# A change to a kernel

A Trainium2 kernel in raw Bass. Each change is traced through the code before it is run; then its result is given, and at the end why.

## The inputs

From the reference program:

~~~python
kernel_name = 'mk_seq_postln_d1_jaxref_r2_9bd3cb'
~~~

The reference program's inputs, by name, type and shape:

~~~text
L0_attn_x: float32 [4, 2048, 512]
L0_attn_band_importance: float32 [1, 1024]
L0_attn_Wq: float32 [512, 512]
L0_attn_bq: float32 [512]
L0_attn_Wk: float32 [512, 512]
L0_attn_bk: float32 [512]
L0_attn_Wv: float32 [512, 512]
L0_attn_bv: float32 [512]
L0_attn_Wo: float32 [512, 512]
L0_attn_bo: float32 [512]
L0_attn_gamma: float32 [512]
L0_attn_beta: float32 [512]
L0_ffn_weight: float32 [512, 512]
~~~

## The kernel

This version passes the check below. Parts that the changes do not touch are left out, as marked.

~~~python
from contextlib import ExitStack
import numpy as np
import concourse.bass as bass
from concourse import mybir
ALU = mybir.AluOpType
ACT = mybir.ActivationFunctionType
AX = mybir.AxisListType
F32 = mybir.dt.float32
F32R = mybir.dt.float32r
BF16 = mybir.dt.bfloat16
P = 128
NB, L, D = 4, 2048, 512
NH, HD = 16, 32
LBAND = 1024
TOPK = 3
HG = 4
NG = NH // HG
NS = NB * NG
IC = D // P
QB = 512
NQB = L // QB
NKC = L // P
UNITS = HG * (QB // P) * NQB
SCALE = 1.0 / float(np.sqrt(HD))
LN_EPS = 1e-5
MASKED = -2.0 ** 80
# ... lines 27 to 50 stand in the diff
def pair_steps(eng, step):
    step(0, 0, True, False)
    step(1, 1, True, True)
    with eng.Fori(0, (NPAIR - 2) // 2) as i:
        for par in range(2):
# ... lines 56 to 62 stand in the diff
            return ctx.enter_context(nc.sbuf_tensor(name, shape, dt))
# ... lines 64 to 74 stand in the diff
        wq = sb("wq", [P, IC, P])
        bias = sb("bias", [P, 3 * NG])
        hi = sb("hi", [P, 2, QB], F32R)
        lo = sb("lo", [P, 2, QB], F32R)
        umax = sb("umax", [P, UNITS // NQB, NQB])
        negm = sb("negm", [P, HG * NQB])
        msplit = sb("msplit", [P, 2 * HG * NQB])
        mhi = sb("mhi", [P, HG * NQB], F32R)
        mrow = sb("mrow", [2 * HG * NQB, P], F32R)
        ident = sb("ident", [P, P])
        identb = sb("identb", [P, P], BF16)
        ones = sb("ones", [P, P])
        hadm = sb("hadm", [P, P])
        ternT = sb("ternT", [P, IC, D], BF16)
        wscale = sb("wscale", [P, D])
        small = sb("small", [P, 64])
        band_buf = vst[0:1].rearrange("p a c d -> p (a c d)")[:, 0:2 * (LBAND + 8)].rearrange("p (a n) -> p a n", a=2)
        stats = sb("stats", [P, 2 * TPG, 6])
        mv = sb("mv", [P, 2 * TPG, 2])
        lnv = sb("lnv", [P, 2 * TPG, 4])
        qsc = sb("qsc", [P, TPG, 4])
        rows = prob[:].rearrange("p a b c -> p (a b) c")
# ... lines 97 to 99 left out
        tR = [[rows[:, 8 + 2 * i + t, :] for t in range(2)] for i in range(2)]
        tC = [hi[:, t, :].bitcast(F32) for t in range(2)]
# ... lines 102 to 115 stand in the diff
        band_row = rows[0:1, 8:10, :].rearrange("p a n -> p (a n)")
        band_all = band_buf[0:1, 0, :]
# ... lines 118 to 124 stand in the diff
        had_ld = sem("had_ld")
        bias_ld = sem("bias_ld")
        mask_ld = sem("mask_ld")
        wkv_ld = sem("wkv_ld")
# ... lines 129 to 135 stand in the diff
        c_st = sem("c_st")
        stk_ones = sem("stk_ones")
# ... lines 138 to 144 left out
        tern_c = sem("tern_c")
        kproj = sem("kproj")
        vproj = sem("vproj")
        qproj = sem("qproj")
        k_hi = sem("k_hi")
        k_lo = sem("k_lo")
        v_cp = sem("v_cp")
        q_hi = sem("q_hi")
        q_lo = sem("q_lo")
        msc = sem("msc")
        mred = sem("mred")
# ... lines 156 to 158 left out
        mcp = sem("mcp")
        sc = sem("sc")
        ex = sem("ex")
# ... lines 162 to 168 stand in the diff
        c_xb = sem("c_xb")
        c_xg = sem("c_xg")
# ... lines 171 to 187 left out
        k_stk = [sem("k_stk0"), sem("k_stk1")]
        xk_ld = [sem("xk_ld0"), sem("xk_ld1")]
        c_ldc = [sem(f"c_ldc{t}") for t in range(TPG)]
        c_ldx = [sem(f"c_ldx{t}") for t in range(TPG)]
# ... lines 192 to 249 stand in the diff
                        .then_inc(c_ldc[t], 16)
                def load_rows(k, t):
                    sp.dma_start(tX[t], x[bass.ds(b * L + k * (TPG * P) + t * P, P), :]).then_inc(c_ldx[t], 16)
# ... lines 253 to 260 left out
                def store(k, par, former=True):
                    if former:
                        sp.wait_ge(c_st, (b * NPAIR + k) * (TPG * 16))
                    for t in range(TPG):
                        sp.wait_ge(c_o, (b * NPAIR + k) * TPG + t + 1)
                        sp.dma_start(out[bass.ds(b * L + k * (TPG * P) + t * P, P), :], tA[par][t]).then_inc(c_st, 16)
# ... lines 267 to 280 left out
                wait_alone(sp, c_st, (b + 1) * (NPAIR * TPG * 16), passed)
            sp.dma_start(rows[0:1, 8:10, :], band.rearrange("a (b n) -> a b n", b=2)).then_inc(band_ld, 16)
            sp.dma_start(rows[:, 0:4, :], w_ffn.rearrange("(c p) n -> p c n", p=P)).then_inc(wf_ld, 16)
            load_w(wkv[:, 0], 1, 0).then_inc(wkv_ld, 16)
            load_w(wkv[:, 1], 2, 0).then_inc(wkv_ld, 16)
            load_w(wq[:], 0, 0).then_inc(wq_ld, 16)
            sp.dma_start(bias[:], bqkv).then_inc(bias_ld, 16)
            load_x(xk[:, 0], 0, 0).then_inc(xk_ld[0], 16)
            load_x(xk[:, 1], 0, 1).then_inc(xk_ld[1], 16)
            load_x(xq[:], 0, 0).then_inc(xq_ld, 16)
            sp.dma_start(hadm[:], had).then_inc(had_ld, 16)
            sp.sem_inc(cst, 16)
            sp.wait_ge(stk_ones, 4)
# ... lines 294 to 423 stand in the diff
                    def output_projection(t):
                        pe.wait_ge(c_ldc[t], (g + 1) * 16)
                        if tail:
                            pe.wait_ge(c_n1, g * TPG)
                        for h in range(NG):
                            mm = nc.tensor.matmul(ps_wo[t], tC[t][:, h * P:(h + 1) * P], wo_sb[:, h, :],
                                                  start=h == 0, stop=h == NG - 1)
                        mm.then_inc(c_wo, 1)
                    if head:
                        output_projection(0)
                    if tail:
                        for t in range(TPG):
                            pe.wait_ge(c_w, (g - 1) * TPG + t + 1)
                            for c in range(IC):
                                mm = nc.tensor.transpose(ps_t[t][:, c * P:(c + 1) * P], w[t][:, c * P:(c + 1) * P], ident[:])
                            mm.then_inc(c_wt, 1)
                            pe.wait_ge(c_wtc, (g - 1) * TPG + t + 1)
                            for c in range(IC):
                                mm = nc.tensor.matmul(ps_h[t][:, c * P:(c + 1) * P], a[t][:, c * P:(c + 1) * P], hadm[:],
                                                      start=True, stop=True)
                            mm.then_inc(c_h, 1)
                    if head:
                        output_projection(1)
                    if tail:
                        for t in range(TPG):
                            pe.wait_ge(c_q, (g - 1) * TPG + t + 1)
                            for c in range(IC):
                                mm = nc.tensor.transpose(ps_t[t].bitcast(BF16)[:, c * P:(c + 1) * P],
                                                         a[t].bitcast(BF16)[:, c * P:(c + 1) * P], identb[:])
                            mm.then_inc(c_qt, 1)
                        for t in range(TPG):
                            pe.wait_ge(c_qtc, (g - 1) * TPG + t + 1)
                            for c in range(IC):
                                mm = nc.tensor.matmul(ps_h[t], w[t].bitcast(BF16)[:, c * P:(c + 1) * P], ternT[:, c, :],
                                                      start=c == 0, stop=c == IC - 1)
                            mm.then_inc(c_ffn, 1)
                pair_steps(pe, step)
            pe.wait_ge(idf, 5)
# ... lines 462 to 531 stand in the diff
                    a, w = tA[1 - par], tW[1 - par]
                    former = (g - 1) * TPG
# ... lines 534 to 537 left out
                    if tail:
                        for t in range(TPG):
                            if not head:
                                act.wait_ge(c_st, (former - TPG) * 16)
                            act.wait_ge(c_wt, former + t + 1)
                            nc.scalar.activation(a[t], ps_t[t], ACT.Copy).then_inc(c_wtc, 1)
                        for t in range(TPG):
                            act.wait_ge(c_q1, former + t + 1)
                            act.wait_ge(c_h, former + t + 1)
                            nc.scalar.activation(a[t].bitcast(BF16)[:, 0:D], w[t], ACT.Copy, bias=-MAGIC).then_inc(c_q, 1)
                    if head:
                        roots(chain + 1, slice(0, TPG))
                    if tail:
                        for t in range(TPG):
                            act.wait_ge(c_qt, former + t + 1)
                            act.wait_ge(c_q, former + t + 1)
                            nc.scalar.activation(w[t].bitcast(BF16)[:, 0:D], ps_t[t].bitcast(BF16)[:, 0:D],
                                                 ACT.Copy).then_inc(c_qtc, 1)
                    roots(chain + 1 + head, slice(0 if head else TPG, 2 * TPG if tail else TPG))
                pair_steps(act, step)
            act.sem_inc(oz_cp, 1)
# ... lines 559 to 603 stand in the diff
                nc.vector.tensor_copy(mhi[:], negm[:]).then_inc(mstep, 1)
# ... lines 605 to 617 stand in the diff
                    g = b * NPAIR + k
# ... lines 619 to 622 left out
                    steps = [0]
                    def mark(ins):
                        steps[0] += 1
                        ins.then_inc(c_dve, 1)
                        return steps[0]
                    def own(k):
                        dve.wait_ge(c_dve, base + k)
                    def statistics(col, src):
                        k = mark(nc.vector.bn_stats(stats[:, col, :], src))
                        wait_alone(dve, c_dve, base + k, passed)
                        return mark(nc.vector.bn_aggr(mv[:, col, :], stats[:, col, :]))
                    def inverse_roots(last, number, cols):
                        own(last)
                        nc.vector.tensor_scalar(lnv[:, cols, 0], mv[:, cols, 1], LN_EPS, None, ALU.add).then_inc(c_ve, 1)
# ... lines 637 to 652 left out
                    if tail:
# ... lines 654 to 662 left out
                        for t in range(TPG):
                            own(mark(nc.vector.tensor_scalar(w0[t], ps_h[t], qsc[:, t, 2:3], 7.0, ALU.mult, ALU.min)))
                            nc.vector.tensor_scalar(w0[t], w0[t], -8.0, MAGIC, ALU.max, ALU.add).then_inc(c_q1, 1)
# ... lines 666 to 683 left out
                    if head:
                        for t in range(TPG):
                            normal(t, r[t]).then_inc(c_x1, 1)
                        for t in range(TPG):
                            dve.wait_ge(c_x1, g * TPG + t + 1)
                            a, s, half = r[t], tS[t], D // 2
# ... lines 690 to 707 left out
            nc.vector.tensor_reduce(band_s[:, 0:1], band_row, AX.X, ALU.max, negate=True).then_inc(band_mx, 1)
# ... lines 709 to 715 left out
            nc.vector.tensor_scalar(qmask[:, 0:LBAND], band_all2[:, 0:LBAND], FOUND, MASKED, ALU.is_equal, ALU.mult)\
                .then_inc(mask_ok, 1)
            dve.wait_ge(wf_ld, 16)
            step(nc.vector.tensor_reduce(small[:, 0:IC], wf, AX.X, ALU.add, apply_absolute_value=True))
            step(nc.vector.tensor_scalar(small[:, 0:IC], small[:, 0:IC], 1.0 / D, 1e-5, ALU.mult, ALU.max))
            step(nc.vector.tensor_scalar(small[:, 4:4 + IC], small[:, 0:IC], 0.5, None, ALU.mult))
            step(nc.vector.tensor_scalar(small[:, 8:8 + IC], small[:, 0:IC], -0.5, None, ALU.mult))
            dve.wait_ge(idf, 5)
            for oc in range(IC):
                step(nc.vector.tensor_scalar(neg, wf[:, oc], small[:, 8 + oc:9 + oc], None, ALU.is_lt))
                step(nc.vector.scalar_tensor_tensor(out=ternb[:, oc], in0=wf[:, oc], scalar=small[:, 4 + oc:5 + oc], in1=neg,
                                                    op0=ALU.is_gt, op1=ALU.subtract))
                ins = nc.vector.tensor_scalar(diag[:, oc * P:(oc + 1) * P], ident[:], small[:, oc:oc + 1], None, ALU.mult)
                if oc < IC - 1:
                    step(ins)
# ... lines 731 to 766 stand in the diff
                wait_alone(pool, c_par, (b + 1) * 64, passed)
                def add_bias(k, t, par):
                    pool.wait_ge(c_ldx[t], (b * NPAIR + k + 1) * 16)
                    nc.gpsimd.tensor_tensor(tR[par][t], tX[t], bob, ALU.add).then_inc(c_xb, 1)
                def add_beta(k, t):
                    pool.wait_ge(c_xb, (b * NPAIR + k) * TPG + t + 1)
                    nc.gpsimd.tensor_tensor(tS[t], tX[t], bet, ALU.add).then_inc(c_xg, 1)
                def step(k, par, more=True):
                    g = b * NPAIR + k
                    for t in range(TPG):
                        pool.wait_ge(c_n1, g * TPG + t + 1)
                        pool.wait_ge(c_xg, g * TPG + t + 1)
                        nc.gpsimd.tensor_tensor(tR[par][t], tR[par][t], gam, ALU.mult).then_inc(c_ng, 1)
# ... lines 780 to 791 left out
                with pool.Fori(0, (NPAIR - 2) // 2) as i:
# ... lines 793 to 801 left out
            pool.wait_ge(idf, 4)
# ... lines 803 to 821 stand in the diff
           L0_attn_Wo, L0_attn_bo, L0_attn_gamma, L0_attn_beta, L0_ffn_weight):
# ... lines 823 to 825 left out
    x = np.asarray(L0_attn_x).reshape(NB * L, D)
# ... lines 827 to 829 left out
    def interleave(a):
        return a.reshape(-1, NG, HG, HD).transpose(0, 1, 3, 2).reshape(a.shape)
    wq, wk, wv = (np.asarray(w).T for w in (L0_attn_Wq, L0_attn_Wk, L0_attn_Wv))
    bq, bk, bv = (np.asarray(v) for v in (L0_attn_bq, L0_attn_bk, L0_attn_bv))
    arrays = {
        "x": x,
        "xT": x.T,
# ... lines 837 to 852 left out
~~~

## The check

Each version is built for the chip and then run in the instruction-level simulator with its race detector on. The run must end, and the outputs must be finite and agree with the reference within bounds. A version can fail by a data race, a semaphore race, a deadlock, NaN or inf, wrong values, a read of memory that it has not written, or a refusal by the build. The simulator fills memory that was never written with NaN and refuses most reads of bytes that still belong to an earlier tile. The race detector takes semaphore waits and drains, with what follows from them, as order. Queue order serves between TensorE's matmuls and transposes, except in the row-tile case below; on another engine it does not order a compute instruction's write after an earlier compute instruction's read, whatever the distance. It also counts as data races, when nothing orders them, two engines on one PSUM bank and 32-partition quadrant, reads included; two matmuls from different row tiles of one tiling mode into one bank and quadrant; and two Pool instructions in which different Q7 cores both read or both write the same 16 partitions, the cores being counted from each operand's start partition. A wait on an engine's compute instruction covers its earlier compute instructions. Most reads of SBUF or PSUM bytes last written under another tensor's name are refused, padding included.

## Change 1, to the kernel above

~~~diff
--- before.py
+++ after.py
@@ -27,24 +27,32 @@
 MAGIC = 1.5 * 2.0 ** 23
 RMASK, RM0, RSTACK, RALL = 96, 97, 97, 99
 PAD, FOUND = -5.0, -7.0
-NPB = 4
+NPB = 6
 NSTK = 3 * 16
-POOL_CHUNKS = [0, 1, 2, 4, 5, 7, 8, 10, 11]
-NADD = len(POOL_CHUNKS) - 1
-ADD_OF = {c: max(i - 1, 0) for i, c in enumerate(POOL_CHUNKS)}
-PE_FIRST = next(c for c in range(NKC) if c not in POOL_CHUNKS)
-FIRST_UNITS = 1
+NBLK = NG * NQB
+NSB, NMB = 3, 3
+PE_SUMS = [2, 5, 8, 11, 14, 15]
+POOL_SUMS = [c for c in range(NKC) if c not in PE_SUMS]
+NADD = len(POOL_SUMS) - 1
+ADD_OF = {c: max(i - 1, 0) for i, c in enumerate(POOL_SUMS)}
+UNIT_CHUNKS = range(1, 14)
 TPG = 2
 NPAIR = L // P // TPG
 CHAINS = 2 * NPAIR + 1
 D_FIRST, D_BOTH, D_LAST = 28, 42, 19
 D_BATCH = D_FIRST + (NPAIR - 1) * D_BOTH + D_LAST
-def unit_steps():
-    places = [(c, i) for c in range(FIRST_UNITS, NKC - 1) for i in ((0, 1, 2, 2) if c in POOL_CHUNKS else (0, 1, 1, 2, 2, 3))]
-    steps = {}
+def unit_places():
+    places = {c: [[], [], [], []] for c in range(NKC)}
     for u in range(UNITS):
-        steps.setdefault(places[u * len(places) // UNITS], []).append(u)
-    return steps
+        c, k = divmod(u * 5 * len(UNIT_CHUNKS) // UNITS, 5)
+        places[UNIT_CHUNKS[c]][min(k, 3)].append(u)
+    return places
+def former_chunk(c):
+    if c >= NPB:
+        return c - NPB, False
+    return max(k for k in range(NKC) if k % NPB == c), True
+def block_of(eng, b, i):
+    return eng.Fori(b * NBLK + i, b * NBLK + i + 1)
 def wait_alone(eng, sem, value, passed):
     eng.wait_ge(sem, value)
     eng.sem_inc(passed, 1)
@@ -56,7 +64,7 @@
             step(i * 2 + (2 + par), par, True, True)
     step(NPAIR, 0, False, True)
 def build(nc, x, xT, wT, bqkv, woT, w_ffn, band, gamma, beta, bo, had, out):
-    units_at = unit_steps()
+    units_at = unit_places()
     ctxT = nc.dram_tensor("ctxT_dram", (NS, P, L), F32, kind="Internal").ap()
     with ExitStack() as ctx:
         def sb(name, shape, dt=F32):
@@ -64,11 +72,12 @@
         def sem(name):
             return ctx.enter_context(nc.semaphore(name))
         kst = [sb(f"kst{i}", [P, HG, L], F32R) for i in range(2)]
-        qcur = sb("qcur", [P, NQB, HG, QB], F32R)
-        qnew = sb("qnew", [P, HG, QB], F32R)
+        qst = [sb(f"qst{i}", [P, HG, QB], F32R) for i in range(2)]
         vst = sb("vst", [P, 2, NKC, P])
         prob = sb("prob", [P, NPB, HG, QB])
         acc = sb("acc", [P, HG, QB])
+        obuf = sb("obuf", [P, QB])
+        zinv = sb("zinv", [P, QB])
         xk = sb("xk", [P, 2, IC, QB])
         xq = sb("xq", [P, IC, QB])
         wkv = sb("wkv", [P, 2, IC, P])
@@ -102,14 +111,14 @@
         tX = [lo[:, t, :].bitcast(F32) for t in range(2)]
         wo_sb = vst[:, 1].rearrange("p c d -> p (c d)").rearrange("p (g n) -> p g n", g=IC)
         gam, bet, bob = acc[:, 0, :], acc[:, 1, :], acc[:, 2, :]
-        ps_s = ctx.enter_context(nc.psum_tensor("ps_s", [P, HG, QB], F32))
+        ps_s = ctx.enter_context(nc.psum_tensor("ps_s", [P, NSB, QB], F32))
         ps_o = ctx.enter_context(nc.psum_tensor("ps_o", [P, QB], F32))
         ps_z = ctx.enter_context(nc.psum_tensor("ps_z", [P, QB], F32))
-        ps_m = ctx.enter_context(nc.psum_tensor("ps_m", [P, 2, QB], F32))
+        ps_m = ctx.enter_context(nc.psum_tensor("ps_m", [P, NMB, QB], F32))
         ps_wo = [ps_s[:, t, :] for t in range(2)]
-        ps_h = [ps_s[:, 2 + t, :] for t in range(2)]
+        ps_h = [ps_s[:, 2, :], ps_m[:, 2, :]]
         ps_t = [ps_o[:, :], ps_z[:, :]]
-        zbuf, obuf = (prob[:, (NKC - 1) % NPB, h, :] for h in (2, 3))
+        ps_tern = [ps_s[:, 0, :], ps_s[:, 1, :], ps_s[:, 2, :], ps_m[:, 2, :]]
         wf = rows[:, 0:4, :]
         ternb = rows[:, 4:6, :].rearrange("p a n -> p (a n)").bitcast(BF16).rearrange("p (c n) -> p c n", c=IC)
         neg, diag = rows[:, 6, :], rows[:, 7, :]
@@ -118,7 +127,7 @@
         band_e, band_e_pad = band_all[:, 0:LBAND], band_all[:, LBAND:]
         band_all2 = band_buf[0:1, 1, :]
         band_s = small[0:1, 16:32]
-        qmask = qnew[0:1].rearrange("p h x -> p (h x)")
+        qmask = qst[0][0:1].rearrange("p h x -> p (h x)")
         passed = sem("passed")
         band_ld = sem("band_ld")
         wf_ld = sem("wf_ld")
@@ -129,7 +138,6 @@
         wq_ld = sem("wq_ld")
         xq_ld = sem("xq_ld")
         q_stk = sem("q_stk")
-        q_copy = sem("q_copy")
         q_cur = sem("q_cur")
         cst = sem("cst")
         c_par = sem("c_par")
@@ -162,7 +170,7 @@
         pv = sem("pv")
         padd = sem("padd")
         zdone = sem("zdone")
-        zinv = sem("zinv")
+        zrec = sem("zrec")
         oz_cp = sem("oz_cp")
         cnorm = sem("cnorm")
         cbias = sem("cbias")
@@ -192,58 +200,56 @@
         block = ctx.enter_context(nc.Block())
         @block.sync
         def _(sp):
-            def load_x(dst, stage, blk):
-                b = (stage >> 2) & (NB - 1)
-                return sp.dma_start(dst, xT.rearrange("(c p) t -> p c t", p=P)[:, :, bass.ds(b * L + blk * QB, QB)])
-            def load_w(dst, which, stage):
-                g = stage & (NG - 1)
-                return sp.dma_start(dst, wT[which].rearrange("(c p) n -> p c n", p=P)[:, :, bass.ds(g * P, P)])
+            def batch_of(b, blk):
+                return b if blk < NBLK else (b + 1) & (NB - 1)
+            def load_x(dst, batch, blk):
+                return sp.dma_start(dst, xT.rearrange("(c p) t -> p c t", p=P)[:, :, bass.ds(batch * L + blk * QB, QB)])
+            def load_w(dst, which, g):
+                return sp.dma_start(dst, wT[which].rearrange("(c p) n -> p c n", p=P)[:, :, g * P:(g + 1) * P])
             def stack(dst, parts, done):
                 for r, part in enumerate(parts):
                     sp.dma_start(dst[HD * r:HD * r + HD].bitcast(F32), part.bitcast(F32)).then_inc(done, 16)
-            def keys(stage, par):
+            def keys(stage, b, s):
+                par = s % 2
                 for t in range(NQB):
                     wait_alone(sp, vproj, stage * NQB + t + 1, passed)
                     if t < 2:
-                        load_x(xk[:, t], stage, t + 2).then_inc(xk_ld[t], 16)
+                        load_x(xk[:, t], batch_of(b, s * NQB), t + 2).then_inc(xk_ld[t], 16)
                     else:
-                        load_x(xk[:, t - 2], stage + 1, t - 2).then_inc(xk_ld[t - 2], 16)
+                        load_x(xk[:, t - 2], batch_of(b, (s + 1) * NQB), t - 2).then_inc(xk_ld[t - 2], 16)
                     sp.wait_ge(k_hi, stage * NQB + t + 1)
                     sp.wait_ge(k_lo, stage * NQB + t + 1)
                     stack(kst[par][:, :, t * QB:(t + 1) * QB], (hi[:, t % 2], lo[:, t % 2], hi[:, t % 2]),
                           k_stk[t % 2])
-                load_w(wkv[:, 0], 1, stage + 1).then_inc(wkv_ld, 16)
-                load_w(wkv[:, 1], 2, stage + 1).then_inc(wkv_ld, 16)
-            def queries(f):
+                load_w(wkv[:, 0], 1, (s + 1) % NG).then_inc(wkv_ld, 16)
+                load_w(wkv[:, 1], 2, (s + 1) % NG).then_inc(wkv_ld, 16)
+            def queries(f, b, k):
                 sp.wait_ge(q_hi, f + 1)
                 sp.wait_ge(q_lo, f + 1)
-                stack(qnew[:], (hi[:, 0], hi[:, 0], lo[:, 0]), q_stk)
-                load_x(xq[:], (f + 1) >> 2, (f + 1) & 3).then_inc(xq_ld, 16)
-                load_w(wq[:], 0, (f + 1) >> 2).then_inc(wq_ld, 16)
-            def copy(f, j):
-                sp.wait_ge(q_stk, (f + 1) * NSTK)
-                sp.dma_start(qcur[0:RMASK, bass.ds(j, 1)].rearrange("p a h x -> p (a h x)").bitcast(F32),
-                             qnew[0:RMASK].rearrange("p h x -> p (h x)").bitcast(F32)).then_inc(q_copy, 16)
-                wait_alone(sp, q_copy, (f + 1) * 16, passed)
-            def maxima(f, j):
+                stack(qst[k % 2], (hi[:, 0], hi[:, 0], lo[:, 0]), q_stk)
+                load_x(xq[:], batch_of(b, k + 1), (k + 1) % NQB).then_inc(xq_ld, 16)
+                load_w(wq[:], 0, (k + 1) // NQB % NG).then_inc(wq_ld, 16)
+            def maxima(f, k):
                 sp.wait_ge(mcp, f + 1)
                 for r in range(2):
-                    row = qcur[RM0 + r:RM0 + r + 1, bass.ds(j, 1)].rearrange("p a h x -> p (a h x)")
+                    row = qst[k % 2][RM0 + r:RM0 + r + 1].rearrange("p h x -> p (h x)")
                     sp.dma_start(row.bitcast(F32), mrow[HG * NQB * r:HG * NQB * (r + 1), :].bitcast(F32)).then_inc(q_cur, 16)
-            def store_context(n, stage, j):
-                wait_alone(sp, cbias, n + 1, passed)
-                sp.dma_start(ctxT[bass.ds(stage, 1), :, bass.ds(j * QB, QB)].rearrange("s p l -> p (s l)"), obuf)\
+            def store_context(n, i, stage):
+                wait_alone(sp, cbias, n + 2, passed)
+                j = i % NQB
+                sp.dma_start(ctxT[bass.ds(stage, 1), :, j * QB:(j + 1) * QB].rearrange("s p l -> p (s l)"), obuf[:])\
                     .then_inc(cst, 16)
             def tokens(b):
-                wait_alone(sp, pv, (b + 1) * (NG * NQB * NKC), passed)
-                sp.wait_ge(cst, (b + 1) * (NG * NQB * 16) + 16)
+                wait_alone(sp, pv, (b + 1) * (NBLK * NKC) + NKC, passed)
+                sp.wait_ge(zdone, (b + 1) * NBLK + 1)
+                sp.wait_ge(cst, (b + 1) * (NBLK * 16) + 16)
                 sp.dma_start(wo_sb, woT.rearrange("(g p) n -> p g n", p=P)).then_inc(c_par, 16)
                 sp.dma_start(gam, gamma.partition_broadcast(P)).then_inc(c_par, 16)
                 sp.dma_start(bet, beta.partition_broadcast(P)).then_inc(c_par, 16)
                 sp.dma_start(bob, bo.partition_broadcast(P)).then_inc(c_par, 16)
                 for t in range(2):
                     sp.wait_ge(k_stk[t], (b * NG + NG + 1) * (2 * NSTK))
-                sp.wait_ge(q_stk, (b * (NG * NQB) + NG * NQB + NQB + 1) * NSTK)
+                sp.wait_ge(q_stk, (b * NBLK + NBLK + 2) * NSTK)
                 def load_context(k, t):
                     sp.dma_start(tC[t].rearrange("p (g n) -> p g n", g=NG),
                                  ctxT.rearrange("s p l -> p s l")[:, bass.ds(b * NG, NG), bass.ds(k * (TPG * P) + t * P, P)])\
@@ -294,130 +300,118 @@
             sp.wait_ge(mask_ok, 2)
             for par in range(2):
                 for h in range(HG):
-                    sp.dma_start(kst[par][RMASK:RMASK + 1, h].bitcast(F32),
-                                 qnew[0:1].rearrange("p h x -> p (h x)").bitcast(F32)).then_inc(mask_ld, 16)
+                    sp.dma_start(kst[par][RMASK:RMASK + 1, h].bitcast(F32), qmask.bitcast(F32)).then_inc(mask_ld, 16)
             sp.wait_ge(mask_ld, 2 * HG * 16)
-            keys(0, 0)
-            queries(0)
-            with sp.Fori(0, NQB) as j:
-                copy(j, j)
-                queries(j + 1)
-                maxima(j, j)
+            keys(0, 0, 0)
+            queries(0, 0, 0)
+            maxima(0, 0)
+            queries(1, 0, 1)
             with sp.Fori(0, NB) as b:
-                with sp.Fori(0, NG // 2) as half:
-                    for par in range(2):
-                        stage = b * NG + half * 2 + par
-                        keys(stage + 1, 1 - par)
-                        with sp.Fori(0, NQB) as j:
-                            n = stage * NQB + j
-                            wait_alone(sp, sc, (n + 1) * (2 * NKC), passed)
-                            copy(n + NQB, j)
-                            queries(n + (NQB + 1))
-                            maxima(n + NQB, j)
-                            store_context(n, stage, j)
+                for i in range(NBLK):
+                    with block_of(sp, b, i) as n:
+                        s = i // NQB
+                        if i % NQB == 0:
+                            keys((n >> 2) + 1, (n >> 4) & (NB - 1), s + 1)
+                        maxima(n + 1, i + 1)
+                        wait_alone(sp, sc, (n + 1) * (HG * NKC), passed)
+                        queries(n + 2, (n >> 4) & (NB - 1), i + 2)
+                        store_context(n, i, (n >> 2) & (NS - 1))
                 tokens(b)
             sp.wait_ge(c_st, NS * NQB * 16)
             sp.wait_ge(wkv_ld, (NS + 2) * 32)
-            sp.wait_ge(wq_ld, ((NS + 1) * NQB + 2) * 16)
-            sp.wait_ge(xq_ld, ((NS + 1) * NQB + 2) * 16)
-            sp.wait_ge(q_cur, (NS + 1) * NQB * 32)
+            sp.wait_ge(wq_ld, (NS * NQB + 3) * 16)
+            sp.wait_ge(xq_ld, (NS * NQB + 3) * 16)
+            sp.wait_ge(q_cur, (NS * NQB + 1) * 32)
             for t in range(2):
                 sp.wait_ge(xk_ld[t], (NS + 1) * 32 + 16)
         @block.tensor
         def _(pe):
-            def keys(stage, par, first=False):
+            def keys(stage, n=None):
                 pe.wait_ge(wkv_ld, (stage + 1) * 32)
                 for t in range(NQB):
                     pe.wait_ge(xk_ld[t % 2], stage * 32 + (t // 2 + 1) * 16)
                     if t > 0:
                         pe.wait_ge(k_lo, stage * NQB + t)
-                    elif not first:
-                        pe.wait_ge(q_lo, stage * NQB + 1)
+                    elif n is not None:
+                        pe.wait_ge(q_lo, n + 2)
                     for c in range(IC):
                         mm = nc.tensor.matmul(ps_m[:, 0, :], wkv[:, 0, c], xk[:, t % 2, c], start=c == 0, stop=c == IC - 1)
                     mm.then_inc(kproj, 1)
                     if t > 0:
                         pe.wait_ge(v_cp, stage * NQB + t)
-                    elif not first:
-                        pe.wait_ge(mcp, stage * NQB)
+                    elif n is not None:
+                        pe.wait_ge(mcp, n + 1)
                     for u in range(QB // P):
                         for c in range(IC):
                             mm = nc.tensor.matmul(ps_m[:, 1, u * P:(u + 1) * P], xk[:, t % 2, c, u * P:(u + 1) * P],
                                                   wkv[:, 1, c], start=c == 0, stop=c == IC - 1)
                     mm.then_inc(vproj, 1)
-            def queries(f, first=False):
+                pe.wait_ge(k_lo, (stage + 1) * NQB)
+                pe.wait_ge(v_cp, (stage + 1) * NQB)
+            def queries(f):
                 pe.wait_ge(wq_ld, (f + 1) * 16)
                 pe.wait_ge(xq_ld, (f + 1) * 16)
-                if first:
-                    pe.wait_ge(k_lo, NQB)
-                else:
-                    pe.wait_ge(mred, f * UNITS)
                 for c in range(IC):
                     mm = nc.tensor.matmul(ps_m[:, 0, :], wq[:, c], xq[:, c], start=c == 0, stop=c == IC - 1)
                 mm.then_inc(qproj, 1)
-            def unit(u, f, stage, par, first=False):
+            def unit(u, f, k, stage=None):
                 if u == 0:
                     pe.wait_ge(q_stk, (f + 1) * NSTK)
-                    for t in range(2):
-                        pe.wait_ge(k_stk[t], (stage + 1) * (2 * NSTK))
-                    pe.wait_ge(v_cp, (stage + 1) * NQB)
-                elif u == 1 and not first:
-                    pe.wait_ge(mcp, f)
-                elif u >= 2:
-                    pe.wait_ge(mred, f * UNITS + u - 1)
+                    if stage is not None:
+                        for t in range(2):
+                            pe.wait_ge(k_stk[t], (stage + 1) * (2 * NSTK))
+                elif u >= NMB:
+                    pe.wait_ge(mred, f * UNITS + u - NMB + 1)
                 m, kb = divmod(u, NQB)
                 h, qt = divmod(m, QB // P)
-                nc.tensor.matmul(ps_m[:, u % 2, :], qnew[0:RSTACK, h, qt * P:(qt + 1) * P],
-                                 kst[par][0:RSTACK, h, kb * QB:(kb + 1) * QB], start=True, stop=True).then_inc(msc, 1)
+                nc.tensor.matmul(ps_m[:, u % NMB, :], qst[k % 2][0:RSTACK, h, qt * P:(qt + 1) * P],
+                                 kst[k // NQB % 2][0:RSTACK, h, kb * QB:(kb + 1) * QB], start=True, stop=True).then_inc(msc, 1)
             def maxima_to_rows(f, first=False):
                 if not first:
                     pe.wait_ge(q_cur, f * 32)
                 pe.wait_ge(mneg, f + 1)
                 nc.tensor.transpose(ps_m[0:2 * HG * NQB, 1, 0:P], msplit[:], ident[:]).then_inc(mtr, 1)
-            def scores(c, p, par, j):
-                for h in (2 * p, 2 * p + 1):
-                    mm = nc.tensor.matmul(ps_s[:, h, :], kst[par][0:RALL, h, c * P:(c + 1) * P],
-                                          qcur[0:RALL, bass.ds(j, 1), h, :].rearrange("p a x -> p (a x)"),
-                                          start=True, stop=True)
-                mm.then_inc(sc, 1)
+            def score(n, i, c, h, head=False):
+                if c == 0 and h == 0:
+                    pe.wait_ge(q_cur, (n + 1) * 32)
+                if not head or h >= NSB:
+                    pe.wait_ge(ex, n * (HG * NKC) + (HG * c + h - NSB + 1))
+                nc.tensor.matmul(ps_s[:, (i * HG * NKC + HG * c + h) % NSB, :], kst[i // NQB % 2][0:RALL, h, c * P:(c + 1) * P],
+                                 qst[i % 2][0:RALL, h, :], start=True, stop=True).then_inc(sc, 1)
             def column_sums(src, first, last):
                 for h in range(HG):
                     mm = nc.tensor.matmul(ps_z[HD * h:HD * h + HD, :], ones[:, 0:HD], src[:, h, :], start=first, stop=last)
                 return mm
-            def attend(n, f, stage, par, j):
-                pe.wait_ge(q_copy, (n + 1) * 16)
-                pe.wait_ge(q_cur, (n + 1) * 32)
-                scores(0, 0, par, j)
-                scores(0, 1, par, j)
+            def attend(n, i):
                 for c in range(NKC):
-                    if c == NKC - 1:
-                        queries(f + 1)
-                    for p in range(2):
-                        pe.wait_ge(ex, n * (2 * NKC) + 2 * c + p + 1)
+                    for h in range(HG):
                         if c < NKC - 1:
-                            scores(c + 1, p, par, j)
-                        for u in units_at.get((c, p), ()):
-                            unit(u, f, stage + 1, 1 - par)
+                            score(n, i, c + 1, h)
+                        elif i < NBLK - 1:
+                            score(n + 1, i + 1, 0, h)
+                        for u in units_at[c][h]:
+                            unit(u, n + 1, i + 1, (n >> 2) + 1 if i % NQB == NQB - 1 else None)
+                    if c == NKC - 2:
+                        maxima_to_rows(n + 1)
+                        queries(n + 2)
                     if c == 0:
-                        pe.wait_ge(oz_cp, n * 2 + 1)
+                        pe.wait_ge(oz_cp, n + 1)
+                    pe.wait_ge(ex, n * (HG * NKC) + HG * c + HG)
                     for h in range(HG):
-                        mm = nc.tensor.matmul(ps_o[HD * h:HD * h + HD, :], vst[:, par, c, HD * h:HD * h + HD],
+                        mm = nc.tensor.matmul(ps_o[HD * h:HD * h + HD, :], vst[:, i // NQB % 2, c, HD * h:HD * h + HD],
                                               prob[:, c % NPB, h, :], start=c == 0, stop=c == NKC - 1)
-                    if c in POOL_CHUNKS:
-                        mm.then_inc(pv, 1)
-                    for u in units_at.get((c, 2), ()):
-                        unit(u, f, stage + 1, 1 - par)
-                    if c not in POOL_CHUNKS:
-                        column_sums(prob[:, c % NPB], c == PE_FIRST, False).then_inc(pv, 1)
-                    for u in units_at.get((c, 3), ()):
-                        unit(u, f, stage + 1, 1 - par)
-                maxima_to_rows(f)
-                pe.wait_ge(padd, (n + 1) * NADD)
+                    if c in PE_SUMS:
+                        if c == PE_SUMS[0]:
+                            pe.wait_ge(zrec, n + 1)
+                        mm = column_sums(prob[:, c % NPB], c == PE_SUMS[0], False)
+                    mm.then_inc(pv, 1)
+                pe.wait_ge(padd, n * NADD + 2 * NADD)
                 column_sums(acc, False, True).then_inc(zdone, 1)
             def tokens(b):
                 pe.wait_ge(c_par, (b + 1) * 64)
-                pe.wait_ge(oz_cp, (b + 1) * (2 * NG * NQB) + 1)
-                wait_alone(pe, mcp, (b + 1) * (NG * NQB) + NQB, passed)
+                pe.wait_ge(oz_cp, (b + 1) * NBLK + 1)
+                pe.wait_ge(zrec, (b + 1) * NBLK + 1)
+                wait_alone(pe, mcp, (b + 1) * NBLK + 1, passed)
                 def step(k, par, head, tail):
                     g = b * NPAIR + k
                     a, w = tA[1 - par], tW[1 - par]
@@ -462,70 +456,78 @@
             pe.wait_ge(tern_ok, 1)
             for c in range(IC):
                 for oc in range(IC):
-                    nc.tensor.transpose(ps_s[:, c, :].bitcast(BF16)[:, oc * P:(oc + 1) * P],
+                    nc.tensor.transpose(ps_tern[c].bitcast(BF16)[:, oc * P:(oc + 1) * P],
                                         ternb[:, oc, c * P:(c + 1) * P], identb[:])
             for oc in range(IC):
                 mm = nc.tensor.matmul(ps_o[:, oc * P:(oc + 1) * P], ones[:], diag[:, oc * P:(oc + 1) * P], start=True, stop=True)
             mm.then_inc(tern_t, 1)
             pe.wait_ge(mask_ld, 2 * HG * 16)
             pe.wait_ge(tern_c, 5)
-            keys(0, 0, first=True)
-            queries(0, first=True)
-            with pe.Fori(0, NQB) as j:
-                for u in range(UNITS):
-                    unit(u, j, 0, 0, first=True)
-                queries(j + 1)
-                maxima_to_rows(j, first=True)
-                wait_alone(pe, q_cur, (j + 1) * 32, passed)
+            pe.sem_inc(pv, NKC)
+            pe.sem_inc(zdone, 1)
+            keys(0)
+            queries(0)
+            for u in range(UNITS):
+                unit(u, 0, 0, 0)
+            maxima_to_rows(0, first=True)
+            queries(1)
             with pe.Fori(0, NB) as b:
-                with pe.Fori(0, NG // 2) as half:
-                    for par in range(2):
-                        stage = b * NG + half * 2 + par
-                        keys(stage + 1, 1 - par)
-                        with pe.Fori(0, NQB) as j:
-                            n = stage * NQB + j
-                            attend(n, n + NQB, stage, par, j)
+                for i in range(NBLK):
+                    with block_of(pe, b, i) as n:
+                        if i == 0:
+                            for h in range(HG):
+                                score(n, 0, 0, h, head=True)
+                        if i % NQB == 0:
+                            keys((n >> 2) + 1, n)
+                        attend(n, i)
                 tokens(b)
                 wait_alone(pe, c_st, (b + 1) * (NPAIR * TPG * 16), passed)
         @block.scalar
         def _(act):
-            def bias_of(which, stage):
-                return bias[:, bass.ds((stage & (NG - 1)) + which * NG, 1)]
-            def keys(stage, par, first=False):
+            def bias_of(which, s):
+                g = s % NG
+                return bias[:, which * NG + g:which * NG + g + 1]
+            def keys(stage, s, n=None):
                 for t in range(NQB):
-                    if t == 0 and not first:
-                        act.wait_ge(q_stk, (stage * NQB + 1) * NSTK)
+                    if t == 0 and n is not None:
+                        act.wait_ge(q_stk, (n + 2) * NSTK)
                     if t >= 2:
                         act.wait_ge(k_stk[t % 2], stage * (2 * NSTK) + NSTK)
-                    wait_alone(act, kproj, stage * NQB + t + 1, passed)
-                    nc.scalar.activation(hi[:, t % 2], ps_m[:, 0, :], ACT.Identity, bias=bias_of(1, stage)).then_inc(k_hi, 1)
+                    act.wait_ge(kproj, stage * NQB + t + 1)
+                    nc.scalar.activation(hi[:, t % 2], ps_m[:, 0, :], ACT.Identity, bias=bias_of(1, s)).then_inc(k_hi, 1)
                     act.wait_ge(vproj, stage * NQB + t + 1)
-                    nc.scalar.activation(vst[:, par, t * (QB // P):(t + 1) * (QB // P), :].rearrange("p c d -> p (c d)"),
+                    nc.scalar.activation(vst[:, s % 2, t * (QB // P):(t + 1) * (QB // P), :].rearrange("p c d -> p (c d)"),
                                          ps_m[:, 1, :], ACT.Copy).then_inc(v_cp, 1)
-            def queries(f):
-                wait_alone(act, qproj, f + 1, passed)
-                nc.scalar.activation(hi[:, 0], ps_m[:, 0, :], ACT.Identity, bias=bias_of(0, f >> 2)).then_inc(q_hi, 1)
+            def queries(f, k):
+                act.wait_ge(qproj, f + 1)
+                nc.scalar.activation(hi[:, 0], ps_m[:, 0, :], ACT.Identity, bias=bias_of(0, k // NQB)).then_inc(q_hi, 1)
             def maxima_rows(f):
                 act.wait_ge(mtr, f + 1)
                 nc.scalar.activation(mrow[:], ps_m[0:2 * HG * NQB, 1, 0:P], ACT.Copy).then_inc(mcp, 1)
-            def attend(n, f):
-                for c in range(NKC):
-                    for p in range(2):
-                        act.wait_ge(sc, n * (2 * NKC) + 2 * c + p + 1)
-                        if c >= NPB and p == 0:
-                            act.wait_ge(pv, n * NKC + c - NPB + 1)
-                            if c - NPB in POOL_CHUNKS:
-                                act.wait_ge(padd, n * NADD + ADD_OF[c - NPB] + 1)
-                        if c == (NKC - 1) % NPB and p == 1:
-                            act.wait_ge(cst, (n + 1) * 16)
-                        nc.scalar.activation(prob[:, c % NPB, 2 * p:2 * p + 2, :], ps_s[:, 2 * p:2 * p + 2, :],
-                                             ACT.Exp, scale=SCALE).then_inc(ex, 1)
-                queries(f + 1)
-                act.wait_ge(pv, (n + 1) * NKC)
-                nc.scalar.activation(obuf, ps_o[:], ACT.Copy).then_inc(oz_cp, 1)
-                maxima_rows(f)
-                act.wait_ge(zdone, n + 1)
-                nc.scalar.activation(zbuf, ps_z[:], ACT.Copy).then_inc(oz_cp, 1)
+            def exponential(n, i, c, h):
+                act.wait_ge(sc, n * (HG * NKC) + HG * c + h + 1)
+                if h == 0:
+                    k, before = former_chunk(c)
+                    act.wait_ge(pv, n * NKC + k + 1 + (0 if before else NKC))
+                    if k in POOL_SUMS:
+                        act.wait_ge(padd, n * NADD + ADD_OF[k] + 1 + (0 if before else NADD))
+                nc.scalar.activation(prob[:, c % NPB, h, :], ps_s[:, (i * HG * NKC + HG * c + h) % NSB, :],
+                                     ACT.Exp, scale=SCALE).then_inc(ex, 1)
+            def attend(n, i, stage):
+                for c in range(1, NKC):
+                    for h in range(HG):
+                        exponential(n, i, c, h)
+                        if c == NKC - 1 and h == 1:
+                            maxima_rows(n + 1)
+                if i % NQB == 0:
+                    act.wait_ge(k_stk[0], (stage + 2) * (2 * NSTK))
+                queries(n + 2, i + 2)
+                if i < NBLK - 1:
+                    for h in range(HG):
+                        exponential(n + 1, i + 1, 0, h)
+                act.wait_ge(pv, n * NKC + 2 * NKC)
+                act.wait_ge(cst, (n + 1) * 16)
+                nc.scalar.activation(obuf[:], ps_o[:], ACT.Copy).then_inc(oz_cp, 1)
             def tokens(b):
                 def step(k, par, head, tail):
                     g = b * NPAIR + k
@@ -559,45 +561,46 @@
             act.wait_ge(band_mx, 1)
             nc.scalar.activation(band_e, band_row, ACT.Exp, bias=band_s[:, 0:1], accum_out=band_s[:, 1:2]).then_inc(band_ex, 1)
             act.wait_ge(bias_ld, 16)
-            keys(0, 0, first=True)
+            keys(0, 0)
             act.wait_ge(k_stk[0], 2 * NSTK)
-            queries(0)
-            with act.Fori(0, NQB) as j:
-                queries(j + 1)
-                maxima_rows(j)
+            queries(0, 0)
+            maxima_rows(0)
+            queries(1, 1)
             with act.Fori(0, NB) as b:
-                with act.Fori(0, NG // 2) as half:
-                    for par in range(2):
-                        stage = b * NG + half * 2 + par
-                        keys(stage + 1, 1 - par)
-                        with act.Fori(0, NQB) as j:
-                            n = stage * NQB + j
-                            attend(n, n + NQB)
+                for i in range(NBLK):
+                    with block_of(act, b, i) as n:
+                        if i == 0:
+                            for h in range(HG):
+                                exponential(n, 0, 0, h)
+                        if i % NQB == 0:
+                            keys((n >> 2) + 1, i // NQB + 1, n)
+                        attend(n, i, n >> 2)
                 tokens(b)
                 wait_alone(act, c_st, (b + 1) * (NPAIR * TPG * 16), passed)
         @block.vector
         def _(dve):
-            def bias_of(which, stage):
-                return bias[:, bass.ds((stage & (NG - 1)) + which * NG, 1)]
-            def low_part(dst, high, which, stage):
-                return nc.vector.scalar_tensor_tensor(out=dst, in0=ps_m[:, 0, :], scalar=bias_of(which, stage),
+            def bias_of(which, s):
+                g = s % NG
+                return bias[:, which * NG + g:which * NG + g + 1]
+            def low_part(dst, high, which, s):
+                return nc.vector.scalar_tensor_tensor(out=dst, in0=ps_m[:, 0, :], scalar=bias_of(which, s),
                                                       in1=high.bitcast(F32), op0=ALU.add, op1=ALU.subtract)
-            def keys(stage, first=False):
+            def keys(stage, s, n=None):
                 for t in range(NQB):
-                    if t == 0 and not first:
-                        dve.wait_ge(q_stk, (stage * NQB + 1) * NSTK)
+                    if t == 0 and n is not None:
+                        dve.wait_ge(q_stk, (n + 2) * NSTK)
                     dve.wait_ge(k_hi, stage * NQB + t + 1)
                     if t >= 2:
                         dve.wait_ge(k_stk[t % 2], stage * (2 * NSTK) + NSTK)
-                    low_part(lo[:, t % 2], hi[:, t % 2], 1, stage).then_inc(k_lo, 1)
-            def queries(f):
+                    low_part(lo[:, t % 2], hi[:, t % 2], 1, s).then_inc(k_lo, 1)
+            def queries(f, k):
                 dve.wait_ge(q_hi, f + 1)
-                low_part(lo[:, 0], hi[:, 0], 0, f >> 2).then_inc(q_lo, 1)
+                low_part(lo[:, 0], hi[:, 0], 0, k // NQB).then_inc(q_lo, 1)
             def maxima(f):
                 for u in range(UNITS):
                     dve.wait_ge(msc, f * UNITS + u + 1)
                     m, kb = divmod(u, NQB)
-                    nc.vector.tensor_reduce(umax[:, m, kb:kb + 1], ps_m[:, u % 2, :], AX.X, ALU.max).then_inc(mred, 1)
+                    nc.vector.tensor_reduce(umax[:, m, kb:kb + 1], ps_m[:, u % NMB, :], AX.X, ALU.max).then_inc(mred, 1)
                 dve.wait_ge(mred, (f + 1) * UNITS)
                 nc.vector.tensor_reduce(negm[:], umax[:], AX.X, ALU.max, negate=True).then_inc(mstep, 1)
                 dve.wait_ge(mstep, f * 2 + 1)
@@ -605,13 +608,10 @@
                 dve.wait_ge(mstep, f * 2 + 2)
                 nc.vector.tensor_copy(msplit[:, 0:HG * NQB], mhi[:].bitcast(F32))
                 nc.vector.tensor_tensor(msplit[:, HG * NQB:], negm[:], mhi[:].bitcast(F32), ALU.subtract).then_inc(mneg, 1)
-            def normalise(n, stage):
-                dve.wait_ge(oz_cp, n * 2 + 3)
-                nc.vector.reciprocal(zbuf, zbuf).then_inc(zinv, 1)
-                dve.wait_ge(zinv, n + 1)
-                nc.vector.tensor_tensor(obuf, obuf, zbuf, ALU.mult).then_inc(cnorm, 1)
-                dve.wait_ge(cnorm, n + 1)
-                nc.vector.tensor_scalar(obuf, obuf, bias_of(2, stage), None, ALU.add).then_inc(cbias, 1)
+            def inverse_sums(n):
+                dve.wait_ge(cbias, n + 1)
+                dve.wait_ge(zdone, n + 2)
+                nc.vector.reciprocal(zinv[:], ps_z[:]).then_inc(zrec, 1)
             def tokens(b):
                 wait_alone(dve, c_par, (b + 1) * 64, passed)
                 def step(k, par, head, tail):
@@ -731,36 +731,42 @@
             ins.then_inc(tern_ok, 1)
             dve.wait_ge(tern_t, 1)
             for c in range(IC):
-                nc.vector.tensor_copy(ternT[:, c, :], ps_s[:, c, :].bitcast(BF16)[:, 0:D]).then_inc(tern_c, 1)
+                nc.vector.tensor_copy(ternT[:, c, :], ps_tern[c].bitcast(BF16)[:, 0:D]).then_inc(tern_c, 1)
             nc.vector.tensor_copy(wscale[:], ps_o[:]).then_inc(tern_c, 1)
             dve.wait_ge(bias_ld, 16)
-            keys(0, first=True)
-            queries(0)
-            with dve.Fori(0, NQB) as j:
-                maxima(j)
-                queries(j + 1)
+            dve.sem_inc(zrec, 1)
+            keys(0, 0)
+            queries(0, 0)
+            maxima(0)
+            queries(1, 1)
             with dve.Fori(0, NB) as b:
-                with dve.Fori(0, NG // 2) as half:
-                    for par in range(2):
-                        stage = b * NG + half * 2 + par
-                        keys(stage + 1)
-                        with dve.Fori(0, NQB) as j:
-                            n = stage * NQB + j
-                            maxima(n + NQB)
-                            queries(n + (NQB + 1))
-                            normalise(n, stage)
+                for i in range(NBLK):
+                    with block_of(dve, b, i) as n:
+                        if i % NQB == 0:
+                            keys((n >> 2) + 1, i // NQB + 1, n)
+                        maxima(n + 1)
+                        queries(n + 2, i + 2)
+                        inverse_sums(n)
                 tokens(b)
                 wait_alone(dve, c_st, (b + 1) * (NPAIR * TPG * 16), passed)
         @block.gpsimd
         def _(pool):
+            def normalise(n, i):
+                pool.wait_ge(oz_cp, n + 2)
+                pool.wait_ge(zrec, n + 2)
+                nc.gpsimd.tensor_tensor(obuf[:], obuf[:], zinv[:], ALU.mult).then_inc(cnorm, 1)
+                wait_alone(pool, cnorm, n + 1, passed)
+                g = 2 * NG + i // NQB
+                nc.gpsimd.tensor_scalar(obuf[:], obuf[:], 1.0, bias[:, g:g + 1], ALU.mult, ALU.add).then_inc(cbias, 1)
             def attend(n):
-                for i in range(NADD):
-                    c = POOL_CHUNKS[i + 1]
-                    pool.wait_ge(ex, n * (2 * NKC) + 2 * c + 2)
-                    if i == 0:
-                        a = prob[:, POOL_CHUNKS[0] % NPB]
+                for k in range(NADD):
+                    c = POOL_SUMS[k + 1]
+                    pool.wait_ge(ex, n * (HG * NKC) + HG * c + HG)
+                    if k == 0:
+                        pool.wait_ge(zdone, n + 1)
+                        a = prob[:, POOL_SUMS[0] % NPB]
                     else:
-                        pool.wait_ge(padd, n * NADD + i)
+                        pool.wait_ge(padd, n * NADD + NADD + k)
                         a = acc[:]
                     nc.gpsimd.tensor_tensor(acc[:], a, prob[:, c % NPB], ALU.add).then_inc(padd, 1)
             def tokens(b):
@@ -803,19 +809,25 @@
             nc.gpsimd.tensor_copy(identb[:], ident[:]).then_inc(idf, 1)
             pool.wait_ge(idf, 5)
             nc.gpsimd.memset(qmask[:, LBAND:].bitcast(F32), 0.0).then_inc(mask_ok, 1)
-            nc.gpsimd.memset(qcur[RMASK:RALL].bitcast(F32), 1.0).then_inc(stk_ones, 1)
-            pool.wait_ge(stk_ones, 1)
-            nc.gpsimd.memset(qnew[RMASK:RSTACK].bitcast(F32), 1.0).then_inc(stk_ones, 1)
+            for i in range(2):
+                if i > 0:
+                    pool.wait_ge(stk_ones, i)
+                nc.gpsimd.memset(qst[i][RMASK:RALL].bitcast(F32), 1.0).then_inc(stk_ones, 1)
             for i in range(2):
                 pool.wait_ge(stk_ones, 2 + i)
                 nc.gpsimd.memset(kst[i][RMASK:RALL].bitcast(F32), 1.0).then_inc(stk_ones, 1)
             pool.wait_ge(stk_ones, 4)
             pool.wait_ge(mask_ok, 2)
+            pool.sem_inc(padd, NADD)
+            pool.sem_inc(cbias, 1)
             with pool.Fori(0, NB) as b:
-                with pool.Fori(0, NG) as g:
-                    stage = b * NG + g
-                    with pool.Fori(0, NQB) as j:
-                        attend(stage * NQB + j)
+                for i in range(NBLK):
+                    with block_of(pool, b, i) as n:
+                        if i > 0:
+                            normalise(n - 1, i - 1)
+                        attend(n)
+                        if i == NBLK - 1:
+                            normalise(n, i)
                 tokens(b)
                 wait_alone(pool, c_st, (b + 1) * (NPAIR * TPG * 16), passed)
 def kernel(L0_attn_x, L0_attn_band_importance, L0_attn_Wq, L0_attn_bq, L0_attn_Wk, L0_attn_bk, L0_attn_Wv, L0_attn_bv,
~~~

### Trace

1. Hunks in order.
   - Constants: NPB 6, NSB and NMB 3, PE_SUMS and POOL_SUMS, unit places, one-trip `block_of` loops.
   - SBUF: qcur and qnew become two `qst`; obuf and zinv get their own tensors.
   - PSUM: ps_s 3 banks, ps_m 3; ps_h[1] and ps_tern[3] lie in ps_m bank 2; qmask moves to qst[0]; q_copy goes and zrec arrives.
   - Sync, tensor, scalar, vector and gpsimd bodies: scores per head and one block ahead, queries two blocks ahead, reciprocal on Vector, normalisation on Pool.

2. Space. PSUM is 3+1+1+3 = 8 banks, which fits. SBUF per partition: qcur 32, qnew 8 and prob 32 KiB were 72. Now qst 16, prob 48, obuf 2 and zinv 2 make 68, so it shrinks.

3. Unit places. UNITS = 64 and 13 chunks give 65 places. u=0 gives 0, chunk 1. u=63 gives 63*65//64 = 63, divmod by 5 is (12,3), chunk 13. Every unit precedes `if c == NKC - 2`.

4. Score banks. Index j = 4c+h uses bank (i*64 + j)%3 and waits ex >= n*64 + j-2, the exp of j-3. For j=4, ex >= 2. Across blocks, `score(n + 1, i + 1, 0, 0)` waits (n+1)*64-2, exp (15,1). The bank formula uses i*64, continuous inside a batch. At i=0 it restarts at 0; the head skips ex for h<3, but PE has waited on c_st after tokens. h=3 waits ex >= n*64+1. No bank is overwritten early.

5. Does the last chunk deadlock? PE at c=14 issues scores of chunk 15; h=3 needs ex 61 of the block, exp (15,0). It then does `maxima_to_rows(n + 1)` and `queries(n + 2)`. Scalar does exp (15,0) and (15,1), then waits mtr, which PE can reach. Sync's `maxima(n + 1, i + 1)` waits mcp n+2 before the sc wait, and so can issue the rows that PE awaits with q_cur (n+2)*32. Score (n+1,0,3) needs exp (n+1,0,0), which Scalar reaches after (15,3) and qproj n+3. That exp needs pv of chunk 12. The cycle does not form.

6. Prob slots. `former_chunk(0..5)` gives 12,13,14,15,10,11. pv is seeded with 16, so chunk k of block n-1 brings it to n*16+k+1, as waited; the same block adds 16. POOL_SUMS has 10 entries and NADD = 9, seeded with 9. Chunk 12 has ADD_OF 7, waiting n*9+8, which block n-1's add 7 gives. At n=0 this is 8 <= 9 and 13 <= 16. Slots are free of both readers.

7. acc and ps_z. Pool's first add waits zdone n+1; the seed is 1 and block n-1 gives n+1. PE waits padd (n+2)*9, all the block's adds. ps_z is first written at chunk 2 with start on each column quadrant, after zrec n+1. `inverse_sums(n)` waits zdone n+2 before reading the bank. The six PE chunks and ten Pool chunks cover all 16 once.

8. obuf and zinv. Scalar's copy waits cst (n+1)*16, store n-1. Pool waits oz_cp n+2 and zrec n+2, multiplies, waits cnorm n+1, adds bias. The store waits cbias n+2. Reciprocal n waits cbias n+1, which covers Pool's reads of zinv for n-1. Could Sync, stuck in store n-1, block this? Pool's `normalise(n - 1, i - 1)` opens block n and needs only PE, Scalar and Vector work of block n-1. At i=15 Pool normalises in the same block, before tokens. It drains. Both Pool operations are SBUF only, the second with a [P,1] scalar.

9. ps_m with three banks: unit 1 lost its mcp wait. Who orders the rewrite of bank 1 after Scalar's read of the transpose? Unit 1 of block n follows score (n,0,0), which waited q_cur (n+1)*32; Sync issued those DMAs only after mcp n+1. In the prologue, `pe.wait_ge(v_cp, (stage + 1) * NQB)` precedes it. Unit 0 on bank 0 waits q_stk, which follows q_hi and q_lo. Unit 2 follows mneg of the previous f. u>=3 waits mred f*64+u-2, exactly unit u-3. `queries(n + 2)` follows the mneg wait. Keys wait q_lo n+2 and mcp n+1 for banks 0 and 1. Every reuse is ordered by a wait.

10. qst. Sync stacks n+2 into qst[i%2] after sc (n+1)*64, so score n has finished; units for n ran in block n-1. Rows 97 and 98 of n+1 are written while units read rows 0:97, which are disjoint. The mask DMAs out of qst[0] are awaited before the first stack. Ones are written to 96:99 of both tensors before stk_ones reaches 4.

11. hi and lo. Keys at t=0 wait q_stk (n+2)*48. Queries at i%4==0 wait k_stk[0] (stage+2)*96, all stacks of keys stage+1. On other blocks qproj n+3 comes after PE's unit 0 waited q_stk (n+2)*48. For t=1, the older stack was awaited by PE at unit 0 with a stage argument. Vector follows through k_hi and q_hi.

12. kst and vst. At i=3, unit 0 waits k_stk ((n>>2)+2)*96, then score (n+1,0) may read the other kst. Sync rewrites a kst only after a vproj issued behind the old stage's scores. Scalar writes vst after vproj too.

13. Loads and batches. keys with s=4 reads `batch_of(b, 16)` = b+1; queries k+1 reaches 18, also b+1. wq_ld ends at 67*16, q_cur at 65*32, wkv_ld at 18*32, as the final waits say. bias index k//4 % 4 agrees.

14. Tokens. PE waits oz_cp and zrec at (b+1)*16+1 and mcp the same, each the count after i=15. q_stk (16(b+1)+2)*48 matches queries n+2. wo_sb overwrites vst[:,1], while stage 4(b+1) lives in vst[:,0]. acc is free by zdone. Lines 97 to 99 and parts of tokens are left out; nothing printed there names qcur.

15. Vector state. umax and msplit rewrites for f+1 wait msc, issued after PE waited mneg and transposed. Pool's memsets at partition 96 are separated by stk_ones. Seeds by `sem_inc` come from the engine that later increments the same semaphore, so no second source mixes in.

16. Loop bounds are now `b * NBLK + i`; whether the builder takes an expression there, the Trainium skill does not say. It is the main residual doubt. The riskiest access is unit 1 on ps_m bank 1 without mcp, closed by `pe.wait_ge(q_cur, (n + 1) * 32)` behind `sp.wait_ge(mcp, f + 1)`. The forecast is a pass.

Verdict before the run: it passes the check (chance of passing: 80 in 100).

### Result

The version passed the check. It also gave the right result on a Trainium2 chip.

## Why change 1 passed

A near version deadlocked:

~~~text
DeadlockException: Deadlock detected!
simulate(): machine quiescent with 8 timeline(s) still parked — deadlock:
  Core 0: DVE waits for PL, PL waits for DVE.
  The program has branches, so an instruction said to be still to come may never run.
  Core 0: DVE is stuck at I-20011 (EventSemaphore, just before kernel.py:614): cbias (Sem145) is 0 and must be >= 1. PL I-25495 (TensorScalarPtr, kernel.py:760) would add 1, but comes 2 instructions after I-25492, where PL is stuck; 15 more instructions would add to it.
[cut]
~~~

From that version to this one:

~~~diff
--- before.py
+++ after.py
@@ -236,5 +236,5 @@
                     sp.dma_start(row.bitcast(F32), mrow[HG * NQB * r:HG * NQB * (r + 1), :].bitcast(F32)).then_inc(q_cur, 16)
             def store_context(n, i, stage):
-                wait_alone(sp, cbias, n + 1, passed)
+                wait_alone(sp, cbias, n + 2, passed)
                 j = i % NQB
                 sp.dma_start(ctxT[bass.ds(stage, 1), :, j * QB:(j + 1) * QB].rearrange("s p l -> p (s l)"), obuf[:])\
@@ -820,4 +820,5 @@
             pool.wait_ge(mask_ok, 2)
             pool.sem_inc(padd, NADD)
+            pool.sem_inc(cbias, 1)
             with pool.Fori(0, NB) as b:
                 for i in range(NBLK):
~~~

The easiest place to break was the first trip of the new loop between Vector and Pool. `inverse_sums(n)` waits `dve.wait_ge(cbias, n + 1)`, so that Pool has finished with `zinv`. `normalise(n, i)` waits `pool.wait_ge(zrec, n + 2)`, so that the new reciprocal exists.

For n = 0 Vector needs cbias 1. Pool raises cbias only at the end of `normalise(0, 0)`, which needs zrec 2. `dve.sem_inc(zrec, 1)` supplies just 1, and the second increment comes from the waiting reciprocal. `pool.sem_inc(cbias, 1)` opens the loop. After that, reciprocal n waits for normalisation n-1.

The near version lacks that seed. Its message shows it: "cbias (Sem145) is 0 and must be >= 1", with DVE and PL waiting for each other. PL stands 2 instructions before the increment. The message cut does not print the PL wait; it is likely the one on zrec.

The seed moves every cbias count up by one, so the store waits `n + 2`. With `n + 1` and the seed, store 0 could read `obuf` unordered against Scalar's copy and Pool's work (not run).

The deciding rule, that a wait needs an increment that can come before it, follows from the code and the message.

The trace in hindsight. The forecast was right. Step 8 decides it, but never runs n = 0 for cbias. Step 15 only covers "Seeds by `sem_inc`" in general, without the cbias value.

Step 8 is false in "needs only PE, Scalar and Vector work of block n-1": that Vector reciprocal waits cbias n, which for n > 1 is Pool's `normalise(n-2)` and, at n = 1, the seed; Scalar's copy also waits a Sync store.

Step 11 is false in "all stacks of keys stage+1": `k_stk[0]` reaching (stage+2)*96 counts only the stacks of even t, those reading `hi[:, 0]`, which suffices.

Step 10 is false in "are written while units read rows 0:97": Sync writes those rows only after mcp n+2, which follows the last unit of n+1, and the units of n+2 come after PE's wait on q_cur (n+2)*32. The accesses are safe by order as well as disjoint.

Step 14 notes left-out token lines. The pass settles step 16's doubt about the loop bounds.

To carry over. When a change makes two engines wait on each other's semaphores once per block, run the first trip with the starting values, and check that something opens the loop (a seed, work done before the loop, or a first wait that is skipped or already met) and, where it is a seed, that every other wait on the seeded semaphore is shifted with it.
